# Start-up loads of the conditioning vector and the modulation matrix, and the semaphores that their readers wait on, in a fused adaLN attention and recurrent-FFN layer

A Trainium2 kernel in raw Bass, reviewed for correctness before it was run.

## The reference

~~~python
import numpy as np
import jax
import jax.numpy as jnp
def _softmax(x, axis=-1):
    return jax.nn.softmax(x, axis=axis)
def _gelu(x):
    return jax.nn.gelu(x, approximate=True)
def _silu(x):
    return jax.nn.silu(x)
def _sigmoid(x):
    return jax.nn.sigmoid(x)
def _layernorm(x, axis=-1, eps=1e-05):
    m = jnp.mean(x, axis=axis, keepdims=True)
    v = jnp.var(x, axis=axis, keepdims=True)
    return (x - m) / jnp.sqrt(v + eps)
def _scatter_add(tgt, idx, src, axis=0):
    return tgt.at[idx].add(src)
def _segment_sum(src, seg, n):
    return jax.ops.segment_sum(src, seg, n)
kernel_name = 'mk_adaln_d1_jaxref_r4_396dff'
def setup_inputs(seed: int=0):
    np.random.seed(seed)
    _w = jnp.asarray
    def _L0_attn_setup():
        import jax, jax.numpy as jnp
        import numpy as np
        D_MODEL = 256
        N_HEADS = 16
        D_K = D_MODEL // N_HEADS
        key = jax.random.key(seed)
        ks = jax.random.split(key, 9)
        B, L = (2, 512)
        s = 1.0 / np.sqrt(D_MODEL)
        return {'x': jax.random.normal(ks[0], (B, L, D_MODEL), dtype=jnp.float32), 'Wq': jax.random.normal(ks[1], (D_MODEL, D_MODEL), dtype=jnp.float32) * s, 'bq': jnp.zeros((D_MODEL,), dtype=jnp.float32), 'Wk': jax.random.normal(ks[2], (D_MODEL, D_MODEL), dtype=jnp.float32) * s, 'bk': jnp.zeros((D_MODEL,), dtype=jnp.float32), 'Wv': jax.random.normal(ks[3], (D_MODEL, D_MODEL), dtype=jnp.float32) * s, 'bv': jnp.zeros((D_MODEL,), dtype=jnp.float32), 'Wo': jax.random.normal(ks[4], (D_MODEL, D_MODEL), dtype=jnp.float32) * s, 'bo': jnp.zeros((D_MODEL,), dtype=jnp.float32)}
    _L0_attn_in = _L0_attn_setup()
    def _L0_ffn_setup():
        import jax, jax.numpy as jnp
        import numpy as np
        from jax import lax
        T, B, I, M, O = (64, 64, 256, 256, 256)
        def _xavier(key, shape):
            fan_out, fan_in = shape
            limit = float(np.sqrt(6.0 / (fan_in + fan_out)))
            return jax.random.uniform(key, shape, jnp.float32, -limit, limit)
        key = jax.random.key(seed)
        ks = jax.random.split(key, 9)
        x = jax.random.normal(ks[0], (T, B, I), jnp.float32)
        return {'x': x, 'wf': _xavier(ks[1], (M, I)), 'uf': _xavier(ks[2], (M, M)), 'bf': jnp.zeros((M,), jnp.float32), 'wi': _xavier(ks[3], (M, I)), 'ui': _xavier(ks[4], (M, M)), 'bi': jnp.zeros((M,), jnp.float32), 'wc': _xavier(ks[5], (M, I)), 'uc': _xavier(ks[6], (M, M)), 'bc': jnp.zeros((M,), jnp.float32), 'wo': _xavier(ks[7], (O, I)), 'uo': _xavier(ks[8], (O, M)), 'bo': jnp.zeros((O,), jnp.float32), 'in_c': jnp.zeros((M,), jnp.float32)}
    _L0_ffn_in = _L0_ffn_setup()
    _L0_c = _w((lambda *s: np.random.randn(*s).astype(np.float32) * 0.05)(4, 256))
    _L0_wmod = _w((lambda *s: np.random.randn(*s).astype(np.float32) * 0.05)(256, 6 * 256) * 256 ** (-0.5))
    _d = {'L0_attn_x': _L0_attn_in['x'], 'L0_attn_Wq': _L0_attn_in['Wq'], 'L0_attn_bq': _L0_attn_in['bq'], 'L0_attn_Wk': _L0_attn_in['Wk'], 'L0_attn_bk': _L0_attn_in['bk'], 'L0_attn_Wv': _L0_attn_in['Wv'], 'L0_attn_bv': _L0_attn_in['bv'], 'L0_attn_Wo': _L0_attn_in['Wo'], 'L0_attn_bo': _L0_attn_in['bo'], 'L0_ffn_wf': _L0_ffn_in['wf'], 'L0_ffn_uf': _L0_ffn_in['uf'], 'L0_ffn_bf': _L0_ffn_in['bf'], 'L0_ffn_wi': _L0_ffn_in['wi'], 'L0_ffn_ui': _L0_ffn_in['ui'], 'L0_ffn_bi': _L0_ffn_in['bi'], 'L0_ffn_wc': _L0_ffn_in['wc'], 'L0_ffn_uc': _L0_ffn_in['uc'], 'L0_ffn_bc': _L0_ffn_in['bc'], 'L0_ffn_wo': _L0_ffn_in['wo'], 'L0_ffn_uo': _L0_ffn_in['uo'], 'L0_ffn_bo': _L0_ffn_in['bo'], 'L0_ffn_in_c': _L0_ffn_in['in_c'], 'L0_c': _L0_c, 'L0_wmod': _L0_wmod}
    _x0 = _d['L0_attn_x']
    _d['L0_attn_x'] = jax.random.normal(jax.random.fold_in(jax.random.key(seed), 1), (4, 1024, 256), dtype=_x0.dtype)
    del _x0
    return _d
def reference(L0_attn_x, L0_attn_Wq, L0_attn_bq, L0_attn_Wk, L0_attn_bk, L0_attn_Wv, L0_attn_bv, L0_attn_Wo, L0_attn_bo, L0_ffn_wf, L0_ffn_uf, L0_ffn_bf, L0_ffn_wi, L0_ffn_ui, L0_ffn_bi, L0_ffn_wc, L0_ffn_uc, L0_ffn_bc, L0_ffn_wo, L0_ffn_uo, L0_ffn_bo, L0_ffn_in_c, L0_c, L0_wmod):
    def _L0_attn_ref(x, Wq, bq, Wk, bk, Wv, bv, Wo, bo):
        import jax, jax.numpy as jnp
        import numpy as np
        D_MODEL = 256
        N_HEADS = 16
        D_K = D_MODEL // N_HEADS
        B, L, D = x.shape
        H, dk = (N_HEADS, D_K)
        def proj(W, b):
            y = jnp.einsum('bld,ed->ble', x, W) + b
            return y.reshape(B, L, H, dk).transpose(0, 2, 1, 3)
        Q = proj(Wq, bq)
        K = proj(Wk, bk)
        V = proj(Wv, bv)
        scores = jnp.einsum('bhqd,bhkd->bhqk', Q, K) / jnp.sqrt(jnp.float32(dk))
        probs = jax.nn.softmax(scores, axis=-1)
        col_scale = jnp.where(jnp.arange(L) == 0, 0.5, 1.0).astype(probs.dtype)
        combined = probs * col_scale
        out = jnp.einsum('bhqk,bhkd->bhqd', combined, V)
        out = out.transpose(0, 2, 1, 3).reshape(B, L, D)
        return jnp.einsum('bld,ed->ble', out, Wo) + bo
    def _L0_ffn_ref(x, wf, uf, bf, wi, ui, bi, wc, uc, bc, wo, uo, bo, in_c):
        import jax, jax.numpy as jnp
        import numpy as np
        from jax import lax
        T, B, I, M, O = (64, 64, 256, 256, 256)
        def _xavier(key, shape):
            fan_out, fan_in = shape
            limit = float(np.sqrt(6.0 / (fan_in + fan_out)))
            return jax.random.uniform(key, shape, jnp.float32, -limit, limit)
        batch = x.shape[1]
        c0 = jnp.broadcast_to(in_c, (batch, in_c.shape[0]))
        def step(c, xt):
            ft = jax.nn.sigmoid(xt @ wf.T + c @ uf.T + bf)
            it = jax.nn.sigmoid(xt @ wi.T + c @ ui.T + bi)
            gt = jnp.tanh(xt @ wc.T + c @ uc.T + bc)
            c = ft * c + it * gt
            return (c, None)
        c_final, _ = lax.scan(step, c0, x)
        h = jnp.tanh(jnp.einsum('tbi,oi->tbo', x, wo) + c_final @ uo.T + bo)
        return h
    x = L0_attn_x
    mod = (_silu(L0_c) @ L0_wmod).reshape(L0_c.shape[0], 6, 1, -1)
    sa, ca, ga, sb, cb, gb = (mod[:, 0], mod[:, 1], mod[:, 2], mod[:, 3], mod[:, 4], mod[:, 5])
    ga = (2 * (ga >= 0) - 1) * jnp.maximum(jnp.abs(ga), 0.25)
    gb = (2 * (gb >= 0) - 1) * jnp.maximum(jnp.abs(gb), 0.25)
    h = _layernorm(x, axis=-1) * (1 + ca) + sa
    x = x + ga * _L0_attn_ref(h, L0_attn_Wq, L0_attn_bq, L0_attn_Wk, L0_attn_bk, L0_attn_Wv, L0_attn_bv, L0_attn_Wo, L0_attn_bo)
    h = _layernorm(x, axis=-1) * (1 + cb) + sb
    x = x + gb * _L0_ffn_ref(h, L0_ffn_wf, L0_ffn_uf, L0_ffn_bf, L0_ffn_wi, L0_ffn_ui, L0_ffn_bi, L0_ffn_wc, L0_ffn_uc, L0_ffn_bc, L0_ffn_wo, L0_ffn_uo, L0_ffn_bo, L0_ffn_in_c)
    return x
_drawn_inputs = setup_inputs
def setup_inputs(seed=0):
    import zlib
    import numpy as np
    out = dict(_drawn_inputs(seed))
    spreads = {'L0_attn_bq': (0.0, 0.8),
     'L0_attn_bk': (0.0, 2.0),
     'L0_attn_bv': (0.0, 0.329),
     'L0_attn_bo': (0.0, 0.329),
     'L0_ffn_bf': (0.0, 2.0),
     'L0_ffn_bi': (0.0, 2.0),
     'L0_ffn_bc': (0.0, 0.754),
     'L0_ffn_bo': (0.0, 0.476),
     'L0_ffn_in_c': (0.0, 0.8)}
    factors = {'L0_attn_Wq': 2.887,
     'L0_attn_Wk': 2.735,
     'L0_ffn_wf': 3.285,
     'L0_ffn_uf': 6.97,
     'L0_ffn_ui': 4.802}
    for name, (base, spread) in spreads.items():
        noise = np.random.default_rng([zlib.crc32(name.encode()), seed]).standard_normal(out[name].shape)
        drawn = base * np.exp(spread * noise) if base else spread * noise
        out[name] = jnp.asarray(drawn.astype(out[name].dtype))
    for name, factor in factors.items():
        out[name] = (out[name] * factor).astype(out[name].dtype)
    return out
~~~

## The kernel before

This version failed with a semaphore race:

~~~text
SemaphoreRace: Activation (I-7687) waits for semaphore $100 mod_in >= 16, which can be met by SP (I-14666) (incremented it to 16) and also by SP (I-14668) (incremented it to 32): on hardware the wait may pass after either.
~~~

Parts that the change does not touch are left out, as marked.

~~~python
from contextlib import ExitStack
import concourse.bass as bass
from concourse import mybir
F32 = mybir.dt.float32
BF16 = mybir.dt.bfloat16
F32R = mybir.dt.float32r
ALU = mybir.AluOpType
ACT = mybir.ActivationFunctionType
AX = mybir.AxisListType
P = 128
BATCH, L, D = 4, 1024, 256
HEADS = 16
DK = D // HEADS
DT = D // P
TT = L // P
HALF = L // 2
GROUPS = HEADS // 2
KT = L // P
STEPS = GROUPS * KT
BANKS = 3
RING = 4
STACK = 6 * DK
ROWS = STACK + 3
VW = DK + 1
VPITCH = HEADS * VW + 16
SCALE = DK ** -0.5
EPS = 1e-5
GATES = 3
GATE_RING = 4
WQ, WK, WV, WO, WF, WI, WC, WX, UF, UI, UC = range(11)
BQ, BK, BF, BI, BC, C0 = range(6)
BV, BO, BH = range(3)
SA, CA, SB, CB = range(4)
MOD_COLS = (0, 1, 3, 4)
GA, GB = 2, 5
PRODUCTS = ((0, 0), (0, 1), (0, 2), (1, 0), (1, 1), (2, 0))
BLOCKS = [(n, qk, product[qk]) for n, product in enumerate(PRODUCTS) for qk in range(2)]
V_CHUNKS = ((0, 4), (5, 5), (6, 6), (7, 7))
def chunk_of(hp):
    return max(0, hp - 4)
FEATURES = ("oT", "hT", "h2T")
BY_ACT = ("maxT", "oT", "hT", "h2T", "qk", "gate", "mod_rows")
class Phase:
    QKV = [("hT", range(4)), ("qk", range(8)), ("v", range(4))]
    POST = [("oT", range(4)), ("wo", range(4))]
    FFN = [("h2T", range(4)), ("gate", range(6)), ("pre", range(4)), ("gate", range(6, 12))]
# ... lines 47 to 82 left out
PROLOGUE = planned(("modT", [0]), ("hT", range(4)), ("qk", range(4)), ("v", range(4)), ("qk", range(4, 8)),
                   ("modT", [1]), ("mod_rows", range(4)), ("maxT", [GROUPS - 1]))
TAIL = planned(("norm", [0]), ("oT", range(4)), ("wo", range(4)), ("h2T", [0, 1]), ("gate", range(6)),
# ... lines 86 to 105 left out
def adaln_layer(nc, x, w_all, cols_in, rows_in, cT, wmod_in, pieces, x1_spill, pre_spill, out):
    ctx = ExitStack()
    with ctx:
        def sb(name, shape, dt=F32):
            return ctx.enter_context(nc.sbuf_tensor(name, shape, dt))[:]
        def pb(name, shape, dt=F32):
            return ctx.enter_context(nc.psum_tensor(name, shape, dt))[:]
        def sem(name):
            return ctx.enter_context(nc.semaphore(name))
# ... lines 115 to 118 left out
        w_hi = sb("w_hi", [P, 11, DT, D], F32R)
        w_lo = sb("w_lo", [P, 11, DT, D], F32R)
        uo = sb("uo", [P, DT, D])
        cols = sb("cols", [P, 6, DT])
        rows = sb("rows", [P, 3, D])
        xn = sb("xn", [P, TT, D])
        x1 = sb("x1", [P, TT, D])
        o_tok = sb("o_tok", [P, TT, D])
        f_hi = sb("f_hi", [P, DT, L], F32R)
        f_lo = sb("f_lo", [P, DT, L], F32R)
        cell = sb("cell", [P, DT, L])
        cell_hi = sb("cell_hi", [P, DT, HALF], F32R)
        cell_lo = sb("cell_lo", [P, DT, HALF], F32R)
        cell_sum = sb("cell_sum", [P, DT, HALF])
        gates = sb("gates", [P, GATE_RING, HALF])
        whole = sb("whole", [P, 2, HALF])
        rest = sb("rest", [P, HALF])
        parts = sb("parts", [P, 2, 3, HALF], BF16)
        attn = sb("attn", [P, 2, 2, D])
        pre = attn
        o_raw = sb("o_raw", [P, HALF])
        inv_sum = sb("inv_sum", [P, 4, 4])
        max_half = sb("max_half", [P, 2, 2 * TT * 2])
        neg_max = sb("neg_max", [P, TT, 2])
        max_rest = sb("max_rest", [P, TT, 2])
        max_parts = sb("max_parts", [P, TT, 2, 3], BF16)
        max_rows = sb("max_rows", [6, L], BF16)
        cs = sb("cs", [P, DT, BATCH])
        cs_tanh = sb("cs_tanh", [P, DT, BATCH])
        silu = sb("silu", [P, DT, BATCH])
        modT = sb("modT", [P, 4, DT, BATCH])
        mod_rows = sb("mod_rows", [P, 2, BATCH, D])
        ga_bo = sb("ga_bo", [P, BATCH, D])
        stats = sb("stats", [P, 2, TT, 6])
        mean_var = sb("mean_var", [P, 2, TT, 2])
        var_eps = sb("var_eps", [P, 2, TT])
        rstd = sb("rstd", [P, 2, TT])
        minus_half = sb("minus_half", [P, TT])
        ident = sb("ident", [P, P])
        ident_bf = sb("ident_bf", [P, P], BF16)
        wmod = probs.rearrange("p a h l -> p (a h l)")[:, 0:DT * 6 * D].rearrange("p (t n) -> p t n", t=DT)
        silu_wide = probs.rearrange("p a h l -> p (a h l)")[:, DT * 6 * D:].rearrange(
            "p (t b n) -> p t b n", t=DT, b=BATCH)
        raw = [(WQ, WO, gates.rearrange("p n l -> p (n l)")[:, 0:3 * DT * D]),
               (WO, WX, o_tok.rearrange("p n d -> p (n d)")),
               (WX, UC + 1, x1.rearrange("p n d -> p (n d)"))]
        pre_all = stack.rearrange("p s k h l -> p (s k h l)").bitcast(F32).rearrange(
            "p (t n d) -> p t n d", t=BATCH, d=D)
        x1_chunk = probs.rearrange("p a h l -> p a (h l)").rearrange("p a (t n d) -> p a t n d", t=BATCH, d=D)
        result = [xn.rearrange("p (t n) d -> p t n d", t=BATCH),
                  v_next.rearrange("p c e -> p (c e)")[:, 0:BATCH * 2 * D].rearrange(
                      "p (t n d) -> p t n d", t=BATCH, d=D)]
        scoresT = [pb(f"scoresT{i}", [P, HALF]) for i in range(BANKS)]
        scores = [pb(f"scores{i}", [P, HALF]) for i in range(BANKS)]
        acc = pb("acc", [P, HALF])
        aux = pb("aux", [P, HALF])
        turns = [aux] + scoresT + scores
        mod_in = sem("mod_in")
        qkv_in = sem("qkv_in")
        rest_in = sem("rest_in")
        xn_in = sem("xn_in")
        res_in = sem("res_in")
        waited = sem("waited")
        zeros = sem("zeros")
        consts = sem("consts")
        filled_once = sem("filled_once")
        ones = sem("ones")
        silu_seq = sem("silu_seq")
        biases_ready = sem("biases_ready")
        bias_in = sem("bias_in")
        mod_seq = sem("mod_seq")
        cs_tanhed = sem("cs_tanhed")
        silu_ready = sem("silu_ready")
        gate_rows = sem("gate_rows")
        mod_ready = sem("mod_ready")
        scoresT_full = sem("scoresT_full")
        exp_done = sem("exp_done")
        pv_done = sem("pv_done")
        acc_used = sem("acc_used")
        scores_full = sem("scores_full")
        scores_used = sem("scores_used")
        max_seq = sem("max_seq")
        max_split = sem("max_split")
        max_loaded = sem("max_loaded")
        full = sem("full")
        act_read = sem("act_read")
        dve_read = sem("dve_read")
        sums_inverted = sem("sums_inverted")
        stack_in = [sem(f"stack_in{s}") for s in range(RING)]
        v_in = [sem(f"v_in{c}") for c in range(len(V_CHUNKS))]
        v_added = sem("v_added")
        stats_ready = [sem(f"stats_ready{n}") for n in range(2)]
        mean_ready = [sem(f"mean_ready{n}") for n in range(2)]
        var_ready = [sem(f"var_ready{n}") for n in range(2)]
        rstd_ready = [sem(f"rstd_ready{n}") for n in range(2)]
        ln_done = [sem(f"ln_done{n}") for n in range(2)]
        w_split = sem("w_split")
        rounded = sem("rounded")
        split_features = sem("split_features")
        cell_rounded = sem("cell_rounded")
        cell_split = sem("cell_split")
        split_seq = sem("split_seq")
        split_done = sem("split_done")
        parts_out = [sem(f"parts_out{n}") for n in range(2)]
        res_biased = sem("res_biased")
        attn_ready = sem("attn_ready")
        x1_ready = sem("x1_ready")
        x1_out = sem("x1_out")
        pre_ready = sem("pre_ready")
        pre_out = [sem(f"pre_out{n}") for n in range(2)]
        gate_seq = sem("gate_seq")
        gate_sum = sem("gate_sum")
        cell_ready = sem("cell_ready")
        pre_in = sem("pre_in")
        x1_in = [sem(f"x1_in{n}") for n in range(2)]
# ... lines 234 to 257 left out
        def _(pe):
# ... lines 259 to 346 left out
                    pe.wait_ge(ln_done[1], 2 * (ph.b - 1) + k // 2 + 1)
                    one = transpose_tokens(dst, xn, k)
                elif name == "qk":
                    th = k % 2
                    pe.wait_ge(split_features, ph.split("hT", 2 * th + 1))
                    half = slice(th * HALF, (th + 1) * HALF)
                    one = project_features(dst, k // 4, [(f_hi[:, :, half], f_lo[:, :, half], WQ + k // 2 % 2)])
                elif name == "v":
                    pe.wait_ge(split_features, ph.split("hT", 2 * (k // 2) + 1))
                    one = project_tokens(dst, WV, k)
                elif name == "wo":
                    pe.wait_ge(split_features, ph.split("oT", 2 * (k // 2) + 1))
                    one = project_tokens(dst, WO, k)
                elif name == "gate":
                    th, et, gate = k // 6, k // 3 % 2, k % 3
                    pe.wait_ge(split_features, ph.split("h2T", 2 * th + 1))
                    pe.wait_ge(cell_split, 2 * (ph.b - 1) + th + 1)
                    half = slice(th * HALF, (th + 1) * HALF)
                    one = project_features(dst, et, [(f_hi[:, :, half], f_lo[:, :, half], WF + gate),
                                                     (cell_hi, cell_lo, UF + gate)])
                elif name == "pre":
                    pe.wait_ge(split_features, ph.split("h2T", 2 * (k // 2) + 1))
                    one = project_tokens(dst, WX, k)
                elif name == "fin":
                    pe.wait_ge(cell_ready, 2 * BATCH + k // 2 + 1)
                    for c in range(2):
                        for dt in range(DT):
                            one = mm(by_token(dst)[:, c, :], cell[:, dt, (2 * k + c) * P:(2 * k + c + 1) * P],
                                     uo[:, dt, :], start=(dt == 0), stop=(dt == DT - 1))
                elif name == "modT":
                    for m in (2 * k, 2 * k + 1):
                        for dt in range(DT):
                            for kt in range(DT):
                                c0 = MOD_COLS[m] * D + dt * P
                                o = (m * DT + dt) * BATCH
                                one = mm(dst[:, o:o + BATCH], wmod[:, kt, c0:c0 + P], silu[:, kt, :],
                                         start=(kt == 0), stop=(kt == DT - 1))
                elif name == "mod_rows":
                    for c in range(2):
                        for kt in range(DT):
                            col = (GA, GB)[k // 2] * D
                            one = mm(by_token(dst)[:, c, :], silu_wide[:, kt, 2 * (k % 2) + c, :],
                                     wmod[:, kt, col:col + D], start=(kt == 0), stop=(kt == DT - 1))
                one.then_inc(full, 1)
            def steps(ph, prior):
                for i in range(STEPS):
                    ahead = ph.qkv or i // KT < GROUPS - 2
                    for n in range(4):
                        if n == 3 and (prior or i):
                            weigh_values(ph, i)
                        if n == 3 and i in ph.at:
                            fill(ph, *ph.at[i])
                        exponents(ph, i, *divmod(n, 2))
                        if ahead:
                            max_scores(ph, i, *divmod(n, 2))
            pe.wait_ge(consts, 1)
            pe.wait_ge(silu_ready, 1)
            pe.wait_ge(mod_in, 32)
            for _, name, k in before.plan:
                if (name, k) == ("qk", 0):
                    pe.wait_ge(w_split, 2)
                if name == "maxT":
                    break
                fill(before, name, k)
            pe.wait_ge(act_read, before.end()[1] - 1)
            pe.wait_ge(dve_read, before.end()[0])
            for i in range(STEPS - 2 * KT, STEPS):
                for h in range(2):
                    for kh in range(2):
                        max_scores(before, i, h, kh)
                if i == STEPS - KT + 1:
                    fill(before, "maxT", GROUPS - 1)
            steps(first, False)
            pe.wait_ge(w_split, 6)
            pe.wait_ge(rest_in, 48)
            with pe.Fori(1, BATCH - 1) as b:
                steps(mid(b), True)
            steps(last, True)
            weigh_values(after, 0)
            pe.wait_ge(scores_used, 32 * GROUPS * BATCH)
            for _, name, k in after.plan:
                fill(after, name, k)
        @block.scalar
        def _(act):
            run = nc.scalar.activation
            def exponentials(ph, i):
                step = STEPS * ph.b + i
                wait_past(act, pv_done, step - 1)
                for h in range(2):
                    for qh in range(2):
                        m = 4 * i + 2 * h + qh
                        act.wait_ge(scoresT_full, 4 * STEPS * ph.b + m + 1)
                        run(probs[:, i % 2, h, qh * HALF:(qh + 1) * HALF], scoresT[m % BANKS],
                            ACT.Exp).then_inc(exp_done, 1)
            def evacuate_output(ph, k):
                act.wait_ge(pv_done, STEPS * ph.b + KT * k)
                nc.scalar.copy(o_raw[:, :], acc[:, :]).then_inc(acc_used, 1)
            def evacuate(ph, name, k):
                if name not in BY_ACT:
                    return
                act.wait_ge(full, ph.full(name, k))
                src = bank(ph, name, k)
                th, dt = divmod(k, 2)
                half = slice(th * HALF, (th + 1) * HALF)
                if name == "maxT":
                    wait_past(act, max_loaded, 32 * (GROUPS * ph.b + k + 1))
                    nc.scalar.copy(max_rows[:, :], src.bitcast(BF16)[0:6, :]).then_inc(act_read, 1)
                elif name in FEATURES:
                    at = ph.split(name, k)
                    if k >= 2 or name == "oT":
                        wait_past(act, split_features, at - 2)
                    else:
                        wait_past(act, split_done, qk_before(ph, name))
                    if name == "oT":
                        nc.scalar.copy(whole[:, k % 2, :], src).then_inc(act_read, 1)
                    else:
                        t, shift, scale = (ph.b + 1, SA, CA) if name == "hT" else (ph.b - 1, SB, CB)
                        alone(act)
                        run(whole[:, k % 2, :], src, ACT.Identity, bias=modT[:, shift, dt, bass.ds(t, 1)],
                            scale=modT[:, scale, dt, bass.ds(t, 1)]).then_inc(act_read, 1)
                elif name == "qk":
                    n, which, et = k, k // 2 % 2, k // 4
                    if n >= 2:
                        act.wait_ge(split_done, 8 * (ph.b + 1) + n - 1)
                    else:
                        act.wait_ge(split_features, ph.split("hT", n + 2))
                    run(whole[:, n % 2, :], src, ACT.Identity,
                        bias=cols[:, BQ + which, et:et + 1],
                        scale=1.0 if which else SCALE).then_inc(act_read, 1)
                elif name == "mod_rows":
                    b0 = 2 * (k % 2)
                    nc.scalar.copy(mod_rows[:, k // 2, b0:b0 + 2, :], by_token(src)).then_inc(act_read, 1)
                elif name == "gate":
                    et, gate = k // 3 % 2, k % 3
                    if k == 0:
                        act.wait_ge(cell_ready, 2 * ph.b)
                    elif k >= GATE_RING:
                        act.wait_ge(gate_sum, 4 * (ph.b - 1) + (k - GATE_RING) // 3 + 1)
                    run(gates[:, k % GATE_RING, :], src, ACT.Tanh, bias=cols[:, BF + gate, et:et + 1],
                        scale=1.0 if gate == 2 else 0.5).then_inc(act_read, 1)
            def steps(ph, prior):
                for i in range(STEPS):
                    exponentials(ph, i)
                    if i % KT == 0 and (prior or i):
                        evacuate_output(ph, i // KT)
                    if i in ph.at:
                        evacuate(ph, *ph.at[i])
            act.wait_ge(mod_in, 16)
            run(cs_tanh[:, :, :], cs[:, :, :], ACT.Tanh, scale=0.5).then_inc(cs_tanhed, 1)
            act.wait_ge(mod_seq, 1)
            act.wait_ge(biases_ready, 1)
            for _, name, k in before.plan:
                evacuate(before, name, k)
            steps(first, False)
            with act.Fori(1, BATCH - 1) as b:
                steps(mid(b), True)
            steps(last, True)
            evacuate_output(after, 0)
            for _, name, k in after.plan:
                evacuate(after, name, k)
                if name == "fin":
                    act.wait_ge(dve_read, after.read("fin", k))
                    r = result[k % 2]
                    run(r[:, :, :, :], r[:, :, :, :], ACT.Tanh).then_inc(last_tanh, 1)
        @block.vector
        def _(dve):
            v = nc.vector
            def maximum(ph, i, h, kh):
                hp, kt = divmod(i, KT)
                m = 4 * i + 2 * h + kh
                dve.wait_ge(scores_full, 4 * KT * (GROUPS * ph.b + 2) + m + 1)
                col = (2 * kt + h) * 2 + kh
                v.tensor_reduce(max_half[:, hp % 2, col:col + 1], scores[m % BANKS][:, :], AX.X,
                                ALU.max).then_inc(scores_used, 1)
            def split_maxima(ph, hp, stage):
                g = GROUPS * ph.b + hp + 1
                if stage == 0:
                    dve.wait_ge(scores_used, 32 * (g + 1))
                    v.tensor_reduce(neg_max[:, :, :], max_half[:, (hp + 1) % 2, :].rearrange(
                        "p (q h k) -> p q h k", h=2, k=2), AX.X, ALU.max, negate=True).then_inc(max_seq, 1)
                elif stage == 1:
                    dve.wait_ge(max_seq, 4 * g + 1)
                    wait_past(dve, max_loaded, 32 * g)
                    v.tensor_copy(max_parts[:, :, :, 0], neg_max[:, :, :]).then_inc(max_seq, 1)
                    dve.wait_ge(max_seq, 4 * g + 2)
                    v.tensor_tensor(max_rest[:, :, :], neg_max[:, :, :], max_parts[:, :, :, 0],
                                    ALU.subtract).then_inc(max_seq, 1)
                else:
                    dve.wait_ge(max_seq, 4 * g + 3)
                    v.tensor_copy(max_parts[:, :, :, 1], max_rest[:, :, :]).then_inc(max_seq, 1)
                    dve.wait_ge(max_seq, 4 * g + 4)
                    v.tensor_tensor(max_parts[:, :, :, 2], max_rest[:, :, :], max_parts[:, :, :, 1],
                                    ALU.subtract).then_inc(max_split, 1)
            def norm_stats(which, src, tiles):
                for n in tiles:
                    one = v.bn_stats(stats[:, which, n, :], src[:, n, :])
                if tiles[-1] % 4 == 3:
                    one.then_inc(stats_ready[which], 1)
            def norm_moments(which, n, th):
                dve.wait_ge(stats_ready[which], 2 * n + th + 1)
                alone(dve)
                for t in range(4 * th, 4 * th + 4):
                    one = v.bn_aggr(mean_var[:, which, t, :], stats[:, which, t, :])
                one.then_inc(mean_ready[which], 1)
                dve.wait_ge(mean_ready[which], 2 * n + th + 1)
# ... lines 552 to 627 left out
                        [P, 2, D]), ALU.mult).then_inc(dve_read, 1)
                elif name == "pre":
                    t = ph.b - 1
                    if k >= 2 and not ph.by_turns:
                        dve.wait_ge(pre_out[k % 2], 16 * (2 * t + 1))
                    dst = pre[:, k % 2, :, :] if not ph.by_turns else pre_all[:, t, 2 * k:2 * k + 2, :]
                    v.tensor_tensor(dst, by_token(src), rows[:, BH:BH + 1, :].to_broadcast(
                        [P, 2, D]), ALU.add).then_inc(dve_read, 1)
            def stats_after_attention(ph, k):
                dve.wait_ge(x1_ready, 4 * (ph.b - 1) + k + 1)
                norm_stats(1, x1, [2 * k, 2 * k + 1])
            def add_last(k):
                if k == 0:
                    dve.wait_ge(pre_in, 16 * (BATCH - 1))
                if k >= 2:
                    dve.wait_ge(out_done[k % 2], 16 * BATCH)
                dve.wait_ge(dve_read, after.read("pre", k))
                dve.wait_ge(full, after.full("fin", k))
                v.tensor_tensor(result[k % 2].rearrange("p t n d -> p t (n d)"),
                                bank(after, "fin", k).unsqueeze(1).to_broadcast([P, BATCH, HALF]),
                                pre_all[:, :, 2 * k:2 * k + 2, :].rearrange("p t n d -> p t (n d)"),
                                ALU.add).then_inc(dve_read, 1)
            def gate_last(k):
                dve.wait_ge(last_tanh, k + 1)
                r = result[k % 2]
                gb = mod_rows[:, 1, :, :].unsqueeze(2).to_broadcast([P, BATCH, 2, D])
                v.tensor_tensor(r[:, :, :, :], r[:, :, :, :], gb, ALU.mult).then_inc(last_gated, 1)
            def steps(ph):
                for i in range(STEPS):
                    hp, kt = divmod(i, KT)
                    if kt < 3 and (ph.qkv or hp < GROUPS - 1):
                        split_maxima(ph, hp, kt)
                    if ph.qkv or hp < GROUPS - 2:
                        for h in range(2):
                            for kh in range(2):
                                maximum(ph, i, h, kh)
                    if i in ph.at:
                        evacuate(ph, *ph.at[i])
                    if ph.qkv and i == 4:
                        dve.wait_ge(xn_in, 16 * (ph.b + 2))
                    if ph.qkv and 4 <= i < 8:
                        norm_stats(0, xn, [2 * (i - 4), 2 * (i - 4) + 1])
                    if ph.qkv and i in (8, 9):
                        norm_moments(0, ph.b + 1, i - 8)
                    if ph.qkv and i in (10, 11):
                        norm_apply(0, ph.b + 1, xn, i - 10)
                    if ph.post and 14 <= i < 18:
                        stats_after_attention(ph, i - 14)
                    if ph.post and i in (18, 19):
                        norm_moments(1, ph.b - 1, i - 18)
                    if ph.post and i in (20, 21):
                        if ph.qkv:
                            dve.wait_ge(act_read, ph.read("hT", 3))
                        norm_apply(1, ph.b - 1, x1, i - 20)
                    name, k = ph.at.get(i - 1, (None, 0))
                    if name == "gate" and k % 3 == 2:
                        sum_gates(ph, k // 3)
            dve.wait_ge(mod_in, 16)
            dve.wait_ge(cs_tanhed, 1)
            v.scalar_tensor_tensor(silu[:, :, :], cs_tanh[:, :, :], 1.0, cs[:, :, :], ALU.add,
                                   ALU.mult).then_inc(silu_seq, 1)
            dve.wait_ge(silu_seq, 1)
            v.tensor_scalar(silu[:, :, :], silu[:, :, :], 0.5, None, ALU.mult).then_inc(silu_seq, 1)
            dve.wait_ge(silu_seq, 2)
            v.tensor_copy(silu_wide[:, :, :, :], silu[:, :, :].unsqueeze(3).to_broadcast(
                [P, DT, BATCH, P])).then_inc(silu_ready, 1)
            dve.wait_ge(xn_in, 16)
            for th in range(2):
                norm_stats(0, xn, list(range(4 * th, 4 * th + 4)))
                norm_moments(0, 0, th)
            for th in range(2):
                norm_apply(0, 0, xn, th)
            dve.wait_ge(bias_in, 64)
            v.tensor_scalar(cols[:, BQ, :], cols[:, BQ, :], SCALE, None, ALU.mult)
            v.tensor_scalar(cols[:, BF:BI + 1, :], cols[:, BF:BI + 1, :], 0.5, None, ALU.mult).then_inc(biases_ready, 1)
            def evacuate_modulation(k):
                dve.wait_ge(full, before.full("modT", k))
                v.tensor_copy(modT[:, 2 * k:2 * k + 2, :, :].rearrange("p m t b -> p (m t b)"),
                              bank(before, "modT", k)[:, 2 * k * DT * BATCH:(2 * k + 2) * DT * BATCH]).then_inc(dve_read, 1)
                dve.wait_ge(dve_read, before.read("modT", k))
                v.tensor_scalar(modT[:, 2 * k + 1, :, :], modT[:, 2 * k + 1, :, :], 1.0, None, ALU.add).then_inc(mod_seq, 1)
            for _, name, k in before.plan:
                if name == "modT":
                    evacuate_modulation(k)
                if (name, k) == ("modT", 0):
                    v.memset(v_next[:, :, :], 1.0)
                    v.memset(v_now[:, :, :], 1.0).then_inc(filled_once, 1)
                if name == "hT":
                    split_half_tile(before, name, k)
                if name == "v":
                    evacuate(before, "v", k)
                if name == "qk":
                    split(before, k)
            for et in range(DT):
                v.tensor_copy(cell[:, et, :], cols[:, C0, et:et + 1].to_broadcast([P, L])).then_inc(cell_ready, 1)
            for i in range(STEPS - 2 * KT, STEPS):
                hp, kt = divmod(i, KT)
                if hp == GROUPS - 1 and kt == 0:
                    for stage in range(3):
                        split_maxima(before, hp, stage)
                for h in range(2):
                    for kh in range(2):
                        maximum(before, i, h, kh)
            dve.wait_ge(w_split, 4)
            steps(first)
            dve.wait_ge(mod_ready, 3)
            with dve.Fori(1, BATCH - 1) as b:
                steps(mid(b))
            steps(last)
            for _, name, k in after.plan:
                if name == "fin":
                    add_last(k)
                    continue
                if name in FEATURES:
                    split_half_tile(after, name, k)
# ... lines 743 to 903 left out
        def _(sp):
# ... lines 905 to 929 left out
                et, which, th = k // 4, k // 2 % 2, k % 2
                sp.wait_ge(split_done, 8 * (ph.b + 1) + k + 1)
                alone(sp)
                dst = pieces[bass.ds(ph.b + 1, 1), which, :, et * P:(et + 1) * P, th * HALF:(th + 1) * HALF]
                sp.dma_start(dst.rearrange("o c p t -> p (o c) t"), parts[:, k % 2, :, :]).then_inc(parts_out[k % 2], 16)
            def load_residual(ph):
                sp.wait_ge(act_read, ph.base[1])
                alone(sp)
                sp.dma_start(x1[:, :, :], tokens(x[bass.ds(ph.b - 1, 1)].rearrange("o n d -> (o n) d"))).then_inc(res_in, 16)
            def store_pre(ph, k):
                t = ph.b - 1
                sp.wait_ge(dve_read, ph.read("pre", k))
                alone(sp)
                sp.dma_start(pre_spill[:, bass.ds(t, 1), 2 * k:2 * k + 2, :].rearrange("p o n d -> p (o n) d"),
                             pre[:, k % 2, :, :]).then_inc(pre_out[k % 2], 16)
            def store_x1(ph):
                sp.wait_ge(x1_ready, 4 * ph.b)
                alone(sp)
                sp.dma_start(x1_spill[:, bass.ds(ph.b - 1, 1), :, :].rearrange("p o n d -> p (o n) d"),
                             x1[:, :, :]).then_inc(x1_out, 16)
            def store_result(k):
                sp.wait_ge(result_ready, k + 1)
                for t in range(BATCH):
                    sp.dma_start(tokens(out[t])[:, 2 * k:2 * k + 2, :], result[k % 2][:, t]).then_inc(out_done[k % 2], 16)
            def spilled(ph):
                sp.wait_ge(x1_out, 16 * ph.b)
                alone(sp)
                for n in range(2):
                    sp.wait_ge(pre_out[n], 32 * ph.b)
                    alone(sp)
            def steps(ph):
                for i in range(STEPS):
                    hp, kt = divmod(i, KT)
                    if kt == 4 and (ph.qkv or hp < GROUPS - 1):
                        place_maxima(ph, hp)
                    if i == 0 and ph.qkv:
                        sp.wait_ge(act_read, ph.base[1])
                        alone(sp)
                        sp.dma_start(xn[:, :, :], tokens(x[bass.ds(ph.b + 1, 1)].rearrange("o n d -> (o n) d"))
                                     ).then_inc(xn_in, 16)
                    if i == 0 and ph.post:
                        load_residual(ph)
                    if kt == 0 and (ph.qkv or hp + 3 < GROUPS):
                        load_stack(ph, hp)
                    if i == 1:
                        move_values(3, ph.b, GROUPS * ph.b)
                    if kt == 1 and hp >= 5 and ph.qkv:
                        move_values(hp - 5, ph.b + 1, GROUPS * ph.b + V_CHUNKS[hp - 5][1] + 1)
                    name, k = ph.at.get(i - 1, (None, 0))
                    if name == "qk":
                        store_parts(ph, k)
                    if name == "pre":
                        store_pre(ph, k)
                    if ph.post and i == 18:
                        store_x1(ph)
                    if ph.post and i == STEPS - 1:
                        spilled(ph)
            sp.dma_start(cs[:, :, :], cT.rearrange("(t p) b -> p t b", p=P)).then_inc(mod_in, 16)
            sp.dma_start(xn[:, :, :], tokens(x[0])).then_inc(xn_in, 16)
            sp.dma_start(wmod, wmod_in.rearrange("(t p) n -> p t n", p=P)).then_inc(mod_in, 16)
            def load_weights(n):
                lo, hi, dst = raw[n]
                sp.dma_start(dst, w_all[:, lo:hi].rearrange("p u t d -> p (u t d)")).then_inc(rest_in if n else qkv_in, 16)
            load_weights(0)
            sp.dma_start(cols[:, :, :], cols_in).then_inc(bias_in, 16)
            for n in range(3):
                sp.dma_start(rows[:, n, :], rows_in[n].partition_broadcast(P)).then_inc(bias_in, 16)
            load_weights(1)
            load_weights(2)
            sp.dma_start(uo[:, :, :], w_all[:, UC + 1]).then_inc(rest_in, 16)
            sp.wait_ge(ones, 1)
            for k in range(4):
                store_parts(before, k)
            load_stack(before, 5)
            for k in range(4, 8):
                store_parts(before, k)
            load_stack(before, 6)
            sp.wait_ge(filled_once, 1)
            sp.wait_ge(dve_read, before.read("v", 3))
            for c in range(3):
                move_values(c, 0, 0)
            load_stack(before, 7)
            place_maxima(before, GROUPS - 1)
            steps(first)
            sp.wait_ge(w_split, 6)
            with sp.Fori(1, BATCH - 1) as b:
                steps(mid(b))
            steps(last)
            load_residual(after)
            sp.wait_ge(scoresT_full, 4 * STEPS * BATCH)
            for t in range(BATCH - 1):
                sp.dma_start(pre_all[:, t], pre_spill[:, t]).then_inc(pre_in, 16)
            def load_x1(k):
                for t in range(BATCH - 1):
                    sp.dma_start(x1_chunk[:, k % 2, t], x1_spill[:, t, 2 * k:2 * k + 2, :]).then_inc(x1_in[k % 2], 16)
            sp.wait_ge(pv_done, STEPS * BATCH)
            load_x1(0)
            load_x1(1)
            for k in range(4):
                store_result(k)
                if k < 2:
                    load_x1(k + 2)
            for n in range(2):
                sp.wait_ge(out_done[n], 16 * 2 * BATCH)
    return nc
def kernel(**inputs):
    import numpy as np
    import concourse.bacc as bacc
    from concourse.bass_utils import run_bass_kernel_spmd as run
    a = {name: np.asarray(v) for name, v in inputs.items()}
    matrices = [a[f"L0_attn_W{n}"] for n in "qkvo"] + [a[f"L0_ffn_{n}"] for n in
                                                      ("wf", "wi", "wc", "wo", "uf", "ui", "uc", "uo")]
    columns = [a["L0_attn_bq"], a["L0_attn_bk"], a["L0_ffn_bf"], a["L0_ffn_bi"], a["L0_ffn_bc"], a["L0_ffn_in_c"]]
    arrays = {
        "x": a["L0_attn_x"],
        "w_all": np.stack(matrices).transpose(2, 0, 1).reshape(DT, P, 12, D).transpose(1, 2, 0, 3),
        "cols": np.stack(columns).reshape(6, DT, P).transpose(2, 0, 1),
        "rows": np.stack([a["L0_attn_bv"], a["L0_attn_bo"], a["L0_ffn_bo"]]),
        "cT": a["L0_c"].T,
        "wmod": a["L0_wmod"],
    }
# ... lines 1051 to 1053 left out
    args = [nc.dram_tensor(f"in_{n}", v.shape, mybir.dt.from_np(v.dtype), kind="ExternalInput").ap() for n, v in arrays.items()]
    args += [nc.dram_tensor("pieces", (BATCH, 2, 3, D, L), BF16, kind="Internal").ap(),
             nc.dram_tensor("x1_spill", (P, BATCH, TT, D), F32, kind="Internal").ap(),
             nc.dram_tensor("pre_spill", (P, BATCH, TT, D), F32, kind="Internal").ap()]
    args.append(nc.dram_tensor("y", (BATCH, L, D), F32, kind="ExternalOutput").ap())
# ... lines 1059 to 1062 left out
~~~

## The change

The small conditioning load `cs` and the large `wmod` load each get a completion semaphore of their own, `c_in` and `mod_in`. ScalarE and VectorE can then begin the SiLU as soon as `cs` has landed, while `wmod` is still in flight. TensorE waits for `wmod` and for the finished SiLU before it computes the modulation vectors and gate rows. The rest of the pipeline is unchanged.

~~~diff
--- before.py
+++ after.py
@@ -172,8 +172,9 @@
         scores = [pb(f"scores{i}", [P, HALF]) for i in range(BANKS)]
         acc = pb("acc", [P, HALF])
         aux = pb("aux", [P, HALF])
         turns = [aux] + scoresT + scores
+        c_in = sem("c_in")
         mod_in = sem("mod_in")
         qkv_in = sem("qkv_in")
         rest_in = sem("rest_in")
         xn_in = sem("xn_in")
@@ -400,9 +401,9 @@
                         if ahead:
                             max_scores(ph, i, *divmod(n, 2))
             pe.wait_ge(consts, 1)
             pe.wait_ge(silu_ready, 1)
-            pe.wait_ge(mod_in, 32)
+            pe.wait_ge(mod_in, 16)
             for _, name, k in before.plan:
                 if (name, k) == ("qk", 0):
                     pe.wait_ge(w_split, 2)
                 if name == "maxT":
@@ -490,9 +491,9 @@
                     if i % KT == 0 and (prior or i):
                         evacuate_output(ph, i // KT)
                     if i in ph.at:
                         evacuate(ph, *ph.at[i])
-            act.wait_ge(mod_in, 16)
+            act.wait_ge(c_in, 16)
             run(cs_tanh[:, :, :], cs[:, :, :], ACT.Tanh, scale=0.5).then_inc(cs_tanhed, 1)
             act.wait_ge(mod_seq, 1)
             act.wait_ge(biases_ready, 1)
             for _, name, k in before.plan:
@@ -681,9 +682,9 @@
                         norm_apply(1, ph.b - 1, x1, i - 20)
                     name, k = ph.at.get(i - 1, (None, 0))
                     if name == "gate" and k % 3 == 2:
                         sum_gates(ph, k // 3)
-            dve.wait_ge(mod_in, 16)
+            dve.wait_ge(c_in, 16)
             dve.wait_ge(cs_tanhed, 1)
             v.scalar_tensor_tensor(silu[:, :, :], cs_tanh[:, :, :], 1.0, cs[:, :, :], ALU.add,
                                    ALU.mult).then_inc(silu_seq, 1)
             dve.wait_ge(silu_seq, 1)
@@ -983,9 +984,9 @@
                     if ph.post and i == 18:
                         store_x1(ph)
                     if ph.post and i == STEPS - 1:
                         spilled(ph)
-            sp.dma_start(cs[:, :, :], cT.rearrange("(t p) b -> p t b", p=P)).then_inc(mod_in, 16)
+            sp.dma_start(cs[:, :, :], cT.rearrange("(t p) b -> p t b", p=P)).then_inc(c_in, 16)
             sp.dma_start(xn[:, :, :], tokens(x[0])).then_inc(xn_in, 16)
             sp.dma_start(wmod, wmod_in.rearrange("(t p) n -> p t n", p=P)).then_inc(mod_in, 16)
             def load_weights(n):
                 lo, hi, dst = raw[n]
~~~

## The check

The check is the build for the chip, then a run in the instruction-level simulator with its race detector on. The run must end, and the outputs must be finite and agree with the reference within bounds. The ways it can end:

A. it passes
B. a data race: two accesses to the same memory (SBUF, PSUM or DRAM) that nothing orders, a PSUM bank conflict among them
C. a semaphore race: a wait that different increments can meet, or an increment or clear that is not ordered with a wait and can change what the wait sees
D. deadlock or hang: instructions wait on each other for ever, whether the build finds the cycle, the simulator stops, or the run times out
E. NaN or inf turns up in an output or on the way
F. wrong values: finite, but they differ from the reference by more than the check allows
G. a read of memory that was never written or still holds another tile's data, or an access out of bounds
H. the build refuses the kernel: no space, an operand or instruction that the hardware rules do not allow, or a check of the builder such as low-precision accumulation
I. the chip stops the program with an error

## The review, before the run

**The changed loads**

- The old fault: two SP DMAs both added 16 to `mod_in`, and ACT and DVE waited for 16. As the Trainium skill's DMA page (DMA: Bandwidth & Descriptors) states, DMAs from one queue do not complete in order, so 16 did not identify `cs`.
- `c_in` now has one visible increment, on the `cs` DMA. Its two waits are `act.wait_ge(c_in, 16)` and `dve.wait_ge(c_in, 16)`, which are the two engines that read `cs`. Safe.
- `mod_in` now has one visible increment, on the `wmod` DMA. `pe.wait_ge(mod_in, 16)` matches it, so lowering 32 to 16 is required. A leftover 32 in the omitted code would hang, but nothing else visible reads the DMA's data in `wmod`.
- PE no longer waits for `cs` directly and does not read it. `silu_ready` follows DVE's own `c_in` wait.

**SiLU chain**

- ACT writes `cs_tanh` and increments `cs_tanhed`, and DVE waits for it. The in-place halving waits for `silu_seq` 1 and the broadcast for 2. `silu_ready` is on the last write. The value is 0.5·c·(tanh(c/2)+1), which is SiLU.
- `wmod` uses 3072 columns of the flattened `probs`, and `silu_wide` uses the remaining 2·4·128 = 1024. They are disjoint.
- ACT's first `Exp` into `probs` waits for `scoresT_full`, which PE increments after the prologue matmuls that read `wmod`.

**Modulation**

- `modT` 0 fills PSUM columns 0–15 and `modT` 1 fills 16–31, and the evacuation slices agree. The groups in the bank run one after another, so a later start flag does not disturb an unfinished sum.
- DVE waits for its own `dve_read` before adding 1 to the CA and CB rows. ACT waits for `mod_seq` 1 before `hT`. Both `mod_seq` increments come from one in-order engine, so that wait is unambiguous.
- `biases_ready` sits on the second of two DVE writes to `cols`, after `bias_in` 64, which needs all four loads.

**Other DMA semaphores, for the same defect**

- `qkv_in`: one load.
- `rest_in`: three loads, and PE waits for the full 48. The weight-splitting waits are in omitted code. A partial wait there, 16 or 32, would be the same race again.
- `xn_in`: the second load waits for `act_read` at `ph.base[1]`. That comes after DVE has passed its wait for 16, because ACT cannot evacuate `hT` earlier.
- `pre_out`: DVE waits for 32t+16 before overwriting. The next store on that parity needs the `dve_read` that follows this wait.
- `pre_in`: 3·16 = 48, and the wait is for 48.
- `out_done`: 64 per store group. DVE waits for 64 before reusing `result`; the next group needs `result_ready`, which should follow. The final wait is 128.
- `x1_in`: each load adds 48. Loads 2 and 3 are issued only after the store of the result that used the same half.

**Reuse and counts**

- `gates` is a ring of 4. Gate k waits for the sum that consumed gate k−4, and k=0 waits for `cell_ready` 2b. With two initial increments and two per batch, that covers the previous batch.
- `fin` waits for `2 * BATCH + k // 2 + 1`, and 8+1 and 8+2 match the two halves of the last batch.
- `x1` holds raw weights until `w_split` 6. SP waits for that before the loop that loads residuals.
- `pre_all` reuses `stack` after all 4·64·4 exponent matmul groups. `x1_chunk` reuses `probs` after `pv_done` 256.

**Build, numerics and least trust**

The earlier version reached the simulator. The change adds one semaphore to roughly eighty and alters no operand or arithmetic. The earlier report concerns ACT's first wait, so it may have hidden later faults.

The place that deserves the least trust is the omitted GpSimd code. Its waits on `rest_in` and its gate-row handling cannot be read here. The separate `qkv_in`, the per-slot semaphores and PE's wait for 48 suggest an author who waits for full counts.

Chances: A 62%, B 10%, C 12%, D 4%, E 1%, F 6%, G 3%, H 1%, I 1%.

Forecast: A

## The result

The version passed the check.

## Why

**The start-up loads**

The earlier try decides this place. Its report says that the wait `mod_in >= 16` "can be met by SP (I-14666) (incremented it to 16) and also by SP (I-14668) (incremented it to 32)". Two SP loads raised that semaphore by 16 each: first `cs`, then `wmod`, with the `xn` load between them on a semaphore of its own. Nothing made `wmod` wait for `cs`, so a count of 16 did not prove that `cs` had landed.

Now the `cs` load ends in `.then_inc(c_in, 16)` and the `wmod` load in `.then_inc(mod_in, 16)`. Each runs once, outside every loop. `act.wait_ge(c_in, 16)`, `dve.wait_ge(c_in, 16)` and `pe.wait_ge(mod_in, 16)` can therefore each be met by one load only.

The edits on SP and PE had to move together. If PE had kept `pe.wait_ge(mod_in, 32)`, the semaphore would stop at 16 and PE would wait for ever (not run). If ACT had kept `mod_in`, its tanh would wait for `wmod` instead of starting as soon as `cs` has landed (not run). DVE has a second guard, `dve.wait_ge(cs_tanhed, 1)`, which follows ACT's own read of `cs`.

PE lost its direct wait for `cs` and does not need one. It reads `silu` and `silu_wide`, and `pe.wait_ge(silu_ready, 1)` follows the last DVE write of that chain.

**Shared semaphores that remain**

Several DMAs still share a semaphore, but the waits listed here take the full count of those in flight.

- `bias_in` gets one `cols` load and three `rows` loads, and DVE waits for 64.
- `rest_in` gets two weight loads and `uo`, and PE waits for 48.
- `pre_in` gets three loads, and DVE waits for `16 * (BATCH - 1)`, which is 48.
- `out_done` gets four stores per group. DVE waits for 64 before it reuses a `result` half, and SP waits for 128 at the end.

A wait for 16 on `bias_in` would repeat the old fault, because its four loads can be in flight together (not run).

`pre_out` is waited for at `16 * (2 * t + 1)`, half way through a batch. This is sound because the next store of that parity waits for a `dve_read` that DVE gives only after passing this wait.

**Reused memory**

`wmod` and `silu_wide` lie in `probs`, at elements 0–3071 and 3072–4095 per partition, so they do not overlap. ACT's first `Exp` into `probs` waits for `scoresT_full`. PE raises it only after the prologue matmuls that read both.

The raw weights lie in `gates`, `o_tok` and `x1` for a time. `dve.wait_ge(w_split, 4)` stands before `steps(first)`, and `sp.wait_ge(w_split, 6)` stands before the loop that loads residuals into `x1`.

**What the evidence does not settle**

In the passing run the check found no second fault behind the first report. It does not say which line protects each buffer in the parts left out, such as the weight-splitting waits on `rest_in` or the readers of `x1_in`. No run shows whether starting the SiLU before `wmod` lands saves time.

## On a chip

Nothing shown ran on a chip, so timing stays open; the Trainium skill (ScalarE: Activation LUTs) describes `tanh` and `exp` as piecewise cubic approximations with error budgets. The repaired waits do not depend on the order in which the two loads complete, which rests on the code: one load for each semaphore.

## The review in hindsight

The forecast was right. The deciding step was to list, for `c_in` and `mod_in`, every increment and every wait, and to see that PE's target had to fall from 32 to 16. The second useful step was to search the other DMA semaphores for the same defect and to find, in the printed waits, full counts or, as for `pre_out` and `xn_in`, a next increment that depends on the waiter.

The 12% for a semaphore race was reasonable, since the earlier report named ACT's first wait and said nothing about what lay behind it.

One small gap: the review followed the raw weights in `x1` but not those in `gates` or `o_tok`. The printed `dve.wait_ge(w_split, 4)` before `steps(first)` is the line to set against `o_tok`.

## What to carry to other kernels

When two DMAs in flight add to one semaphore, a wait for less than the sum does not say which of them landed; the Trainium skill (DMA: Bandwidth & Descriptors) asks for one semaphore per in-flight slot. Split them, or wait for the full count. After a split, recount every wait on the old semaphore, because a target left at the old sum may never be reached, as here. Then look through the kernel's other shared DMA semaphores for a partial wait whose next increment does not depend on the waiter.
